# A change to a kernel

A Trainium2 kernel in Tile for eight cores. Each change is traced through the code before it is run; then its result is given, and at the end why.

## The inputs

From the reference program:

~~~python
kernel_name = 'mk_prb_d1_jaxref_r8_d7edf2'
_drawn_inputs = setup_float32
def setup_float32(seed: int=0):
    np.random.seed(seed)
    _w = jnp.asarray
    def _L0_attn_setup():
        import jax, jax.numpy as jnp
        import numpy as np
        B, S, E, H = (2, 256, 256, 16)
        D = E // H
        NEG = -1e+30
        def alibi_slopes(n_heads):
            return jnp.asarray(2.0 ** (-8.0 * np.arange(1, n_heads + 1) / n_heads), dtype=jnp.float32)
        key = jax.random.key(0)
        ks = jax.random.split(key, 5)
        sc = 0.02
        return {'x': jax.random.normal(ks[0], (B, S, E), dtype=jnp.float32), 'Wq': jax.random.normal(ks[1], (E, E), dtype=jnp.float32) * sc, 'Wk': jax.random.normal(ks[2], (E, E), dtype=jnp.float32) * sc, 'Wv': jax.random.normal(ks[3], (E, E), dtype=jnp.float32) * sc, 'Wo': jax.random.normal(ks[4], (E, E), dtype=jnp.float32) * sc, 'bo': jnp.zeros((E,), dtype=jnp.float32)}
    _L0_attn_in = _L0_attn_setup()
    def _L0_ffn_setup():
        import jax, jax.numpy as jnp
        import numpy as np
        TOP_K = 2
        key = jax.random.key(0)
        ks = jax.random.split(key, 4)
        G, S, F, E, H = (4, 256, 256, 8, 256)
        return {'x': jax.random.normal(ks[0], (G, S, F), dtype=jnp.float32), 'router_logits': jax.random.normal(ks[1], (F, E), dtype=jnp.float32) * 0.02, 'gating_einsum': jax.random.normal(ks[2], (E, 2, H, F), dtype=jnp.float32) * 0.02, 'linear': jax.random.normal(ks[3], (E, H, F), dtype=jnp.float32) * 0.02, 'per_expert_scale': jnp.ones((E,), dtype=jnp.float32), 'router_scale': jnp.ones((F,), dtype=jnp.float32)}
    _L0_ffn_in = _L0_ffn_setup()
    _d = {'L0_attn_x': _L0_attn_in['x'], 'L0_attn_Wq': _L0_attn_in['Wq'], 'L0_attn_Wk': _L0_attn_in['Wk'], 'L0_attn_Wv': _L0_attn_in['Wv'], 'L0_attn_Wo': _L0_attn_in['Wo'], 'L0_attn_bo': _L0_attn_in['bo'], 'L0_ffn_router_logits': _L0_ffn_in['router_logits'], 'L0_ffn_gating_einsum': _L0_ffn_in['gating_einsum'], 'L0_ffn_linear': _L0_ffn_in['linear'], 'L0_ffn_per_expert_scale': _L0_ffn_in['per_expert_scale'], 'L0_ffn_router_scale': _L0_ffn_in['router_scale']}
    _x0 = _d['L0_attn_x']
    _d['L0_attn_x'] = jax.random.normal(jax.random.fold_in(jax.random.key(0), 1), (4, 1024, 256), dtype=_x0.dtype)
    del _x0
    return _d
def setup_float32(seed=0):
    import zlib
    import numpy as np
    out = dict(_drawn_inputs(seed))
    spreads = {'L0_attn_bo': (0.0, 0.1),
     'L0_ffn_per_expert_scale': (1.0, 0.6),
     'L0_ffn_router_scale': (1.0, 0.6)}
    factors = {'L0_attn_Wq': 8.0,
     'L0_attn_Wk': 8.0,
     'L0_attn_Wv': 3.573,
     'L0_attn_Wo': 3.581,
     'L0_ffn_router_logits': 5.078,
     'L0_ffn_gating_einsum': 4.379,
     'L0_ffn_linear': 4.382}
    for name, (base, spread) in spreads.items():
        noise = np.random.default_rng([zlib.crc32(name.encode()), seed]).standard_normal(out[name].shape)
        drawn = base * np.exp(spread * noise) if base else spread * noise
        out[name] = jnp.asarray(drawn.astype(out[name].dtype))
    for name, factor in factors.items():
        out[name] = (out[name] * factor).astype(out[name].dtype)
    return out
def setup_inputs():
    return {k: jnp.asarray(v).astype(jnp.bfloat16) for k, v in setup_float32(0).items()}
~~~

## The kernel

This version passes the check below.

~~~python
import numpy as np
import ml_dtypes
import concourse.bass as bass
from concourse import mybir
BF = mybir.dt.bfloat16
F32 = mybir.dt.float32
ACT = mybir.ActivationFunctionType
OP = mybir.AluOpType
AX = mybir.AxisListType
PE = mybir.EngineType.PE
ACTE = mybir.EngineType.Activation
NH = 16
NSTEEP = 4
LAST = 3
TOK = np.concatenate([np.arange(0, 128, 2), np.arange(1, 128, 2)])
def input_shard_spec():
    return {"L0_attn_x": (("core_a", "core_b"), None, None)}
def _alibi_factors():
    a = 2.0 ** (-8.0 * np.arange(1, NH + 1) / NH) / 4.0
    tok = (np.arange(8)[None, :] * 128 + TOK[:, None]).astype(np.float64)
    f = np.zeros((128, 8, 28), np.float32)
    for h in range(NSTEEP):
        for v in range(4):
            f[:, :, h * 4 + v] = np.exp(np.minimum(a[h] * (tok - (256 * v + 128)), 60.0))
    for h in range(NSTEEP, NH):
        f[:, :, 12 + h] = np.exp(a[h] * (tok - 512))
    return f
def _masks():
    m = np.zeros((2, 128, 64), np.float32)
    for par in range(2):
        m[par] = TOK[:, None] <= 2 * np.arange(64)[None, :] + par
    return np.concatenate([m, m], axis=2).astype(ml_dtypes.bfloat16)
def _relative():
    tok = (np.arange(8)[:, None] * 128 + TOK[None, :]).reshape(-1)
    r = tok[None, None, :] - 768.0 - 2 * np.arange(128)[None, :, None] - np.arange(2)[:, None, None]
    return np.where(r <= 0, r, -1e30).astype(np.float32)
def _slot(h, j):
    return h * 4 + j if h < NSTEEP else 12 + h
def kernel(tc, ins, outs):
    nc = tc.nc
    out = outs[0]
    x = ins["L0_attn_x"]
    rm = np.stack([(np.arange(128) % 32) < 16, (np.arange(128) % 32) >= 16], axis=1).astype(np.float32)
    c32 = np.concatenate([_alibi_factors().reshape(128, 224), np.tile(np.arange(8.0), (128, 1)), rm], axis=1)
    c32_dram = nc.inline_tensor(np.ascontiguousarray(c32, dtype=np.float32), name="consts32")
    m_dram = nc.inline_tensor(_masks(), name="causal_m")
    c16 = np.eye(128).astype(ml_dtypes.bfloat16)
    i_dram = nc.inline_tensor(c16, name="ident_c")
    rel_dram = nc.inline_tensor(_relative(), name="alibi_rel")
    w_scr = nc.dram_tensor("w_scr", (8, 512), BF)
    with tc.sbuf_pool(name="sb", bufs=1) as sb, tc.sbuf_pool(name="work", bufs=2) as wk, \
            tc.psum_pool(name="psS", bufs=3) as psS, tc.psum_pool(name="psG", bufs=1) as psG, \
            tc.psum_pool(name="psC", bufs=1) as psC:
        DVE = mybir.EngineType.DVE
        manual = tc.manual_schedule()
        manual.__enter__()
        xn_ = sb.tile([128, 8, 256], BF, name="xnat")
        xv = x[0].rearrange("(c p two) e -> p c two e", p=128, two=2)
        def load_x(eng, c):
            eng.dma_start(out=xn_[:, 2 * c:2 * c + 2, :], in_=xv[:, c])
        load_x(nc.sync, 0)
        load_x(nc.scalar, 1)
        load_x(nc.scalar, 3)
        load_x(nc.sync, 2)
        eps_t = sb.tile([128, 2], F32, name="eps_t")
        zer = sb.tile([128, 512], BF, name="zer")
        nc.vector.memset(zer[:], 0.0)
        nc.vector.memset(eps_t[:, 0:1], 1e-5)
        nc.vector.memset(eps_t[:, 1:2], 256e-11)
        nc.scalar.preload_act_table_set("natural_log_exp_and_others")
        ones = sb.tile([128, 128], BF, name="ones")
        c16t = sb.tile([128, 128], BF, name="c16t")
        nc.sync.dma_start(out=c16t[:], in_=i_dram[:, :])
        ident = c16t[:, 0:128]
        wk_ = sb.tile([128, 2, 256], BF, name="wkk")
        wq_ = sb.tile([128, 2, 256], BF, name="wqq")
        wv_ = sb.tile([128, 2, 256], BF, name="wvv")
        wo_ = sb.tile([128, 2, 256], BF, name="woo")
        def load_w(t_, n):
            nc.sync.dma_start(out=t_[:], in_=ins[n].rearrange("(k p) d -> p k d", p=128))
        load_w(wk_, "L0_attn_Wk")
        load_w(wq_, "L0_attn_Wq")
        par = nc.partition_id(engines=[mybir.EngineType.SP, DVE]) % 2
        c32t = sb.tile([128, 234], F32, name="c32t")
        nc.sync.dma_start(out=c32t[:], in_=c32_dram[:, :])
        load_w(wv_, "L0_attn_Wv")
        ff = c32t[:, 0:224].rearrange("p (t s) -> p t s", t=8)
        iota8 = c32t[:, 224:232]
        rmask = c32t[:, 232:234]
        msk = sb.tile([128, 128], BF, name="msk")
        nc.sync.dma_start(out=msk[:], in_=m_dram[bass.ds(par, 1)].rearrange("o p j -> (o p) j"))
        wr = sb.tile([128, 2, 8], BF, name="wr")
        nc.gpsimd.dma_start(out=wr[:], in_=ins["L0_ffn_router_logits"].rearrange("(k p) e -> p k e", p=128))
        rs = sb.tile([128, 2, 1], BF, name="rs")
        nc.gpsimd.dma_start(out=rs[:], in_=ins["L0_ffn_router_scale"].rearrange("(k p o) -> p k o", p=128, o=1))
        pes = sb.tile([128, 8], BF, name="pes")
        nc.gpsimd.dma_start(out=pes[:], in_=ins["L0_ffn_per_expert_scale"][:].partition_broadcast(128))
        xrT = sb.tile([128, 2, 1024], BF, name="xrT")
        for h in range(2):
            nc.sync.dma_start_transpose(out=xrT[:, :, 512 * h:512 * h + 512], in_=x[0, 512 * h:512 * h + 512, :])
        wg = sb.tile([128, 8, 2, 512], BF, name="wg")
        ge = ins["L0_ffn_gating_einsum"]
        def load_gates(e):
            nc.sync.dma_start_transpose(out=wg[:, e], in_=ge[e].rearrange("two h f -> (two h) f"))
        for e in range(5):
            load_gates(e)
        pwarm = psS.tile([128, 1024], F32, name="pwarm", tag="S")
        for i in range(9):
            nc.tensor.matmul(pwarm[:, 0:512], zer[:, 0:128], zer[:], start=True, stop=True)
        PB = {0: [sb.tile([128, 1024], BF, name=f"P0_{i}") for i in range(4)],
              1: [sb.tile([128, 1024], BF, name=f"P1_{i}") for i in range(8)],
              2: [sb.tile([128, 1024], BF, name=f"P2_{i}") for i in range(6)]}
        Vf_ = sb.tile([128, 8, 520], BF, name="V")
        V = Vf_[:, :, 0:504].rearrange("p t (s d) -> p t s d", d=18)
        nc.gpsimd.memset(ones[:], 1.0)
        for b in PB[0]:
            nc.gpsimd.memset(b[:].rearrange("p (a c) -> p a c", c=256)[:, :, 0:64], 0.0)
        nc.gpsimd.memset(Vf_[:, 2:8, 0:288], 0.0)
        nc.gpsimd.memset(Vf_[:, :, 504:520], 0.0)
        st6 = sb.tile([128, 8, 6], F32, name="st6")
        mv = sb.tile([128, 8, 2], F32, name="mv")
        sd = sb.tile([128, 8], F32, name="sd")
        srt = sb.tile([128, 8], F32, name="srt")
        xnn = sb.tile([128, 8, 256], BF, name="xnn")
        xT = sb.tile([128, 2, 1024], BF, name="xT")
        xoT = sb.tile([128, 2, 512], BF, name="xoT")
        KT = sb.tile([128, 2, 1024], BF, name="KT")
        KR = sb.tile([128, 2, 1024], BF, name="KR")
        QT = sb.tile([128, 2, 2, 512], BF, name="QT")
        QR = sb.tile([128, 2, 2, 512], BF, name="QR")
        def stats(c):
            a, b = 2 * c, 2 * c + 1
            nc.vector.bn_stats(st6[:, a, :], xn_[:, a, :])
            nc.vector.bn_stats(st6[:, b, :], xn_[:, b, :])
            nc.vector.bn_aggr(mv[:, a, :], st6[:, a, :])
            nc.vector.bn_aggr(mv[:, b, :], st6[:, b, :])
        def rstd(c):
            cs = slice(2 * c, 2 * c + 2)
            nc.scalar.activation(sd[:, cs], mv[:, cs, 1], ACT.Ln, bias=eps_t[:, 0:1])
            nc.scalar.activation(sd[:, cs], sd[:, cs], ACT.Exp, scale=-0.5)
        def lnorm(c):
            for t in (2 * c, 2 * c + 1):
                nc.vector.tensor_scalar(xnn[:, t, :], xn_[:, t, :], mv[:, t, 0:1], sd[:, t:t + 1], OP.subtract, OP.mult)
        pts = {}
        def trans(c):
            if c % 2:
                pt = psS.tile([128, 2, 1024], BF, name="pt1", tag="S")[:, :, 0:256]
            else:
                pt = psG.tile([128, 2, 256], BF, name="pt", tag="g")[:]
            pts[c] = pt
            for t in range(2):
                for k in range(2):
                    nc.tensor.transpose(pt[:, k].rearrange("p (s t i) -> p t s i", t=2, i=64)[:, t], xnn[:, 2 * c + t, k * 128:k * 128 + 128], ident)
        def trans_out(c):
            nc.scalar.activation(xT[:, :, 256 * c:256 * c + 256], pts[c], ACT.Copy)
        def own(c):
            nc.vector.tensor_copy(
                xoT[:, :, 128 * c:128 * c + 128].rearrange("p k (t i) -> p k t i", i=64),
                xT[:, :, 256 * c:256 * c + 256].rearrange("p k (t i) -> p k t i", i=128)[:, :, :, bass.ds(par * 64, 64)])
        pks, pqs = {}, {}
        def heat(dst, n):
            for _ in range(n):
                nc.tensor.matmul(dst, zer[:, 0:128], zer[:], start=True, stop=True, skip_group_check=True)
        def k_mm(c, hot=0):
            if c < 2:
                pk = psS.tile([128, 1024], F32, name="pk", tag="S")[:, 0:512]
            else:
                pk = psG.tile([128, 512], F32, name="pk3", tag="g")[:]
            pks[c] = pk
            heat(pk, hot)
            for g in range(2):
                for k in range(2):
                    nc.tensor.matmul(pk[:, g * 256:(g + 1) * 256], wk_[:, k, g * 128:(g + 1) * 128], xT[:, k, 256 * c:256 * c + 256], start=(k == 0), stop=(k == 1), skip_group_check=True)
        def q_mm(c):
            cs = slice(128 * c, 128 * c + 128)
            w = 128 if c < 2 else 256
            if c < 3:
                pqs[c] = psC.tile([128, 2, w], F32, name="pq", tag="c")
            pq = pqs[min(c, 2)][:, :, 128 * (c // 3):128 * (c // 3) + 128]
            for g in range(2):
                for k in range(2):
                    nc.tensor.matmul(pq[:, g], wq_[:, k, g * 128:(g + 1) * 128], xoT[:, k, cs], start=(k == 0), stop=(k == 1), skip_group_check=True)
        def q_out(c):
            w = 128 if c < 2 else 256
            nc.vector.tensor_tensor(
                QT[:, :, :, 128 * c:128 * c + w], pqs[c][:].unsqueeze(2).broadcast_to((128, 2, 2, w)),
                rmask.unsqueeze(1).unsqueeze(3).broadcast_to((128, 2, 2, w)), OP.mult)
        def k_out(c):
            pk = pks[c].rearrange("p (g n) -> p g n", g=2)
            if c < 2:
                nc.scalar.activation(KT[:, :, 256 * c:256 * c + 256], pk, ACT.Copy)
            else:
                nc.vector.tensor_copy(KT[:, :, 256 * c:256 * c + 256], pk)
        def vals(c, hot=0):
            pv = (psG if c else psC).tile([128, 2, 256], F32, name="pv", tag="g" if c else "c")
            heat(pv[:].rearrange("p u n -> p (u n)"), hot)
            for u in range(2):
                t = 2 * c + u
                for k in range(2):
                    nc.tensor.matmul(pv[:, u, :], xT[:, k, t * 128:(t + 1) * 128], wv_[:, k], start=(k == 0), stop=(k == 1), skip_group_check=True)
            nc.vector.tensor_tensor(
                V[:, 2 * c:2 * c + 2, 16:28, 0:16], pv[:, :, 64:256].rearrange("p t (h d) -> p t h d", d=16),
                ff[:, 2 * c:2 * c + 2, 16:28].unsqueeze(3).broadcast_to((128, 2, 12, 16)), OP.mult)
            for u in range(2):
                t = 2 * c + u
                nc.vector.tensor_tensor(
                    V[:, t, 0:16, 0:16].rearrange("p (h v) d -> p h v d", v=4)[:, :, c:4],
                    pv[:, u, 0:64].rearrange("p (h d) -> p h d", d=16).unsqueeze(2).broadcast_to((128, 4, 4 - c, 16)),
                    ff[:, t, 0:16].rearrange("p (h v) -> p h v", v=4)[:, :, c:4].unsqueeze(3).broadcast_to((128, 4, 4 - c, 16)), OP.mult)
        wr2 = sb.tile([128, 2, 2, 8], BF, name="wr2")
        lg = sb.tile([128, 4, 8], F32, name="lg")
        mx = sb.tile([128, 4, 8], F32, name="mx")
        th = sb.tile([128, 4], F32, name="th")
        w_bf = sb.tile([128, 8, 4], BF, name="w_bf")
        rsf = sb.tile([128, 2], F32, name="rsf")
        wrf = sb.tile([128, 2, 8], F32, name="wrf")
        cm = sb.tile([128, 8], F32, name="cm")
        def split_weights():
            nc.gpsimd.tensor_copy(wr2[:, :, 0], wrf[:])
            nc.gpsimd.tensor_tensor(wr2[:, :, 1], wrf[:], wr2[:, :, 0], OP.subtract)
        def router_weights():
            pcs = psG.tile([128, 2, 8], F32, name="pcs", tag="g")
            for k in range(2):
                nc.tensor.matmul(pcs[:], ones[:], wr2[:, k], start=(k == 0), stop=(k == 1))
            nc.vector.tensor_reduce(cm[:], pcs[:].rearrange("p two e -> p e two"), AX.X, OP.add)
            nc.vector.scalar_tensor_tensor(wrf[:], cm[:].unsqueeze(1).broadcast_to((128, 2, 8)), -1.0 / 256, wrf[:], OP.mult, OP.add)
            split_weights()
        oh = sb.tile([128, 2, 4, 8], F32, name="oh")
        pr = sb.tile([128, 2, 4], F32, name="pr")
        def router():
            pl = psG.tile([128, 4, 2, 2, 8], F32, name="pl", tag="g")
            for t in range(8):
                for k in range(2):
                    nc.tensor.matmul(pl[:, t // 2, t % 2], xrT[:, k, 256 * (t // 2) + t % 2:256 * (t // 2) + 256:2], wr2[:, k], start=(k == 0), stop=(k == 1), skip_group_check=True)
            lga = sb.tile([128, 4, 16], F32, name="lga")
            nc.vector.tensor_reduce(lga[:].rearrange("p c (t e) -> p c t e", e=8), pl[:].rearrange("p c t two e -> p c t e two"), AX.X, OP.add)
            nc.vector.tensor_copy(lg[:], lga[:, :, bass.ds(par * 8, 8)])
        def router_top():
            ix = sb.tile([128, 4, 8], mybir.dt.uint32, name="ix")
            for t in range(4):
                nc.vector.max(mx[:, t], lg[:, t])
            for t in range(4):
                nc.vector.max_index(ix[:, t], mx[:, t], lg[:, t])
            nc.vector.tensor_tensor(th[:], mx[:, :, 0], mx[:, :, 1], OP.subtract)
            nc.vector.tensor_tensor(th[:], th[:], srt[:].rearrange("p (c two) -> p c two", two=2)[:, :, bass.ds(par, 1)].rearrange("p c o -> p (c o)"), OP.mult)
            ixf = sb.tile([128, 4, 2], F32, name="ixf")
            nc.vector.tensor_copy(ixf[:], ix[:, :, 0:2])
            for s in range(2):
                nc.vector.tensor_tensor(oh[:, s], ixf[:, :, s].unsqueeze(2).broadcast_to((128, 4, 8)), iota8.unsqueeze(1).broadcast_to((128, 4, 8)), OP.is_equal)
        def router_gates():
            nc.scalar.activation(pr[:, 1], th[:], ACT.Exp, scale=-1.0)
        def router_out():
            nc.vector.tensor_scalar(pr[:, 0], pr[:, 1], 1.0, None, OP.add)
            nc.vector.reciprocal(pr[:, 0], pr[:, 0])
            nc.vector.tensor_tensor(pr[:, 1], pr[:, 1], pr[:, 0], OP.mult)
            nc.vector.tensor_tensor(oh[:], oh[:], pr[:].unsqueeze(3).broadcast_to((128, 2, 4, 8)), OP.mult)
            nc.vector.tensor_tensor(oh[:, 0], oh[:, 0], oh[:, 1], OP.add)
            nc.vector.tensor_tensor(w_bf[:].rearrange("p e c -> p c e"), oh[:, 0], pes[:].unsqueeze(1).broadcast_to((128, 4, 8)), OP.mult)
        wb = sb.tile([128, 8, 512], BF, name="wb")
        def weights_out():
            pw = psG.tile([32, 128], BF, name="pw", tag="g")
            nc.tensor.transpose(pw[:], w_bf[:].rearrange("p e c -> p (e c)"), ident)
            wT = sb.tile([32, 128], BF, name="wT")
            nc.vector.tensor_copy(wT[:], pw[:])
            nc.sync.dma_start(out=w_scr[:, :].rearrange("e (c n) -> (e c) n", n=128), in_=wT[:])
        def wb_load():
            for q in range(2):
                nc.sync.dma_start(out=wb[:, 4 * q:4 * q + 4], in_=w_scr[4 * q:4 * q + 4, :].partition_broadcast(128))
        gg = sb.tile([128, 16, 512], BF, name="gg")
        hh = sb.tile([128, 16, 512], BF, name="hh")
        def gate_half(u, half, direct=False):
            e, m = u // 2, u % 2
            c0 = 256 * half + 128 * m
            pg = psG.tile([128, 512], F32, name="pg", tag="g")
            for k in range(2):
                nc.tensor.matmul(pg[:], wg[:, e, k, c0:c0 + 128], xoT[:, k], start=(k == 0), stop=(k == 1))
            if half:
                nc.vector.tensor_tensor(hh[:, u], pg[:], wb[:, e], OP.mult)
                if direct:
                    nc.vector.tensor_tensor(hh[:, u], hh[:, u], gg[:, u], OP.mult)
            elif direct:
                nc.scalar.activation(gg[:, u], pg[:], ACT.Gelu_apprx_tanh)
            else:
                nc.vector.tensor_copy(gg[:, u], pg[:])
        def gelu_batch(a, b, eng):
            nc.scalar.activation(gg[:, a:b], gg[:, a:b], ACT.Gelu_apprx_tanh)
            eng.tensor_tensor(hh[:, a:b], hh[:, a:b], gg[:, a:b], OP.mult)
        pca = sb.tile([128, 4, 16, 18], F32, name="pca")
        good = sb.tile([128, 4], F32, name="good")
        every = [sb.tile([128, 8, 256], BF, name=f"every{j}") for j in range(4)]
        fin = [sb.tile([128, 256], BF, name=f"fin{j}") for j in range(4)]
        outv = out.rearrange("b (j p two) f -> j p b (two f)", p=128, two=2)
        count = {0: 0, 1: 0, 2: 0}
        def s_pair(j, pair, hot=0):
            w = (256, 512, 768, 1024)[j]
            tiles_, streams = [], []
            for heads in pair:
                ps = psS.tile([128, 1024], F32, name="ps", tag="S")
                if not tiles_:
                    heat(ps[:, 0:512], hot)
                tiles_.append(ps)
                banks = ([], [])
                for i, h in enumerate(heads):
                    b = i * w
                    for t in [2 * j + 1, 2 * j] + list(range(2 * j)):
                        o, q0 = b + 256 + 128 * t, 128 * j
                        if t == 2 * j:
                            o = b + 128
                        elif t > 2 * j:
                            o, q0 = b + 64, 128 * j + 64
                        banks[o // 512].append((ps, h, t, o, q0))
                streams += banks
            for i in range(max(map(len, streams))):
                for q in streams:
                    for ps, h, t, o, q0 in q[i:i + 1]:
                        n = 128 * (j + 1) - q0
                        g, qd, hp = h // 8, (h % 8) // 2, h % 2
                        kk, qq = KT, QT
                        if j >= 2 and o >= 512:
                            kk, qq, qd = KR, QR, (qd + 2) % 4
                        r = slice(32 * qd, 32 * qd + 32)
                        nc.tensor.matmul(ps[:, o:o + n], kk[r, g, t * 128:(t + 1) * 128], qq[r, g, hp, q0:q0 + n], start=True, stop=True, skip_group_check=True)
            return tiles_
        def s_exp(j, heads, ps, eng):
            kind = min(j, 2)
            P = PB[kind][count[kind] % len(PB[kind])]
            count[kind] += 1
            w = (256, 512, 768, 1024)[j]
            nh = len(heads)
            Pv = P[:, 0:nh * w].rearrange("p (a b) -> p a b", b=w)
            Sv = ps[:, 0:nh * w].rearrange("p (a b) -> p a b", b=w)
            nc.scalar.activation(Pv[:, :, 64:w], Sv[:, :, 64:w], ACT.Exp, scale=0.25)
            eng.tensor_tensor(Pv[:, :, 64:192], Pv[:, :, 64:192], msk[:].unsqueeze(1).broadcast_to((128, nh, 128)), OP.mult)
            return P
        st = {}
        def start_acc(j):
            pc = psC.tile([128, 16, 32], F32, name="pc", tag="c")
            nc.tensor.matmul(pc[:].rearrange("p h d -> p (h d)"), zer[:, 0:128], zer[:], start=True, stop=False, skip_group_check=True)
            st[j] = pc
        def pv_tile(j, heads, P):
            if j not in st:
                start_acc(j)
            w = (256, 512, 768, 1024)[j]
            for i, h in enumerate(heads):
                for t in range(2 * j + 2):
                    o = i * w + (256 + 128 * t if t < 2 * j else 128 if t == 2 * j else 0)
                    nc.tensor.matmul(st[j][:, h, :], P[:, o:o + 128], Vf_[:, t, 18 * _slot(h, j):18 * _slot(h, j) + 32], start=False, stop=(t == 2 * j + 1), skip_group_check=True)
        def norm(j):
            src = pca[:, j] if j != LAST else st[j][:]
            rc = wk.tile([128, 16], F32, name="rc")
            nc.vector.reciprocal(rc[:], src[:, :, 16])
            cn = wk.tile([128, 16, 16], BF, name="cn", bufs=4)
            nc.vector.tensor_tensor(cn[:], src[:, :, 0:16], rc[:].unsqueeze(2).broadcast_to((128, 16, 16)), OP.mult)
            if j == LAST:
                nc.vector.tensor_copy(pca[:, j, :, 16:18], st[j][:, :, 16:18])
            norms[j] = cn
        def check(j):
            ok = wk.tile([128, 3, 16], F32, name="ok")
            nc.vector.tensor_scalar(ok[:, 0], pca[:, j, :, 16], 1e-25, None, OP.is_ge)
            nc.vector.tensor_scalar(ok[:, 1], pca[:, j, :, 16], 1e30, None, OP.is_le)
            nc.vector.scalar_tensor_tensor(ok[:, 2], pca[:, j, :, 16], 1e30, pca[:, j, :, 17], OP.mult, OP.is_ge)
            nc.vector.tensor_reduce(good[:, j:j + 1], ok[:], AX.XY, OP.min)
        pos = {}
        def down(j, q):
            if q == 0:
                pos[j] = psG.tile([128, 256], F32, name="po", tag="g")
            for u in range(4 * q, 4 * q + 4):
                nc.tensor.matmul(pos[j][:], hh[:, u, j * 128:(j + 1) * 128], lin[:, u // 2, u % 2], start=(u == 0), stop=False, skip_group_check=True)
        cTs = {}
        def ctx_t(*js):
            pt = psC.tile([128, len(js), 2, 128], BF, name="ptc", tag="c")
            for i, j in enumerate(js):
                for k in range(2):
                    nc.tensor.transpose(pt[:, i, k], norms[j][:, 8 * k:8 * k + 8].rearrange("p h d -> p (h d)"), ident)
            cT = wk.tile([128, len(js), 2, 128], BF, name="cT", tag=f"cT{len(js)}")
            nc.vector.tensor_copy(cT[:], pt[:])
            for i, j in enumerate(js):
                cTs[j] = cT[:, i]
        def finish(j, cc, again=False):
            po = pos[j]
            for k in range(2):
                nc.tensor.matmul(po[:], cTs[j][:, k], wo_[:, k], start=False, stop=(k == 1), skip_group_check=True)
            nc.vector.tensor_tensor(fin[j][:, 0:256], po[:], xb[:, j], OP.add)
            cc.remote_dma_broadcast_einops(every[j][:], fin[j][:], remote_sem=cc.sems[j], repeat="R p f -> S p R f")
        def store(j, cc):
            cc.wait_inc(cc.sems[j], 16, acquire=[every[j][:]])
            nc.sync.dma_start(out=outv[j], in_=every[j][:].rearrange("p (b two) f -> p b (two f)", two=2))
        flags = sb.tile([128, 8, 2], BF, name="flags")
        mine = sb.tile([128, 2], BF, name="mine")
        nc.vector.memset(mine[:], 1.0)
        pairs = [(0, [[8 * g + 4 * i + q for q in range(4)] for i in range(2)]) for g in range(2)]
        pairs += [(1, [[8 * g + hp + 4 * i, 8 * g + hp + 4 * i + 2] for i in range(2)]) for g in range(2) for hp in range(2)]
        for j in (2, 3):
            pairs += [(j, [[8 * g + 4 * i + hp], [8 * g + 4 * i + hp + 2]]) for g in range(2) for i in range(2) for hp in range(2)]
        lin = sb.tile([128, 8, 2, 256], BF, name="lin")
        xo = sb.tile([128, 4, 256], BF, name="xown")
        bo_b = sb.tile([128, 256], BF, name="bo_b")
        xb = sb.tile([128, 4, 256], F32, name="xb")
        xov = x[0].rearrange("(j p two) e -> two p j e", two=2, p=128)
        pend, norms = [], {}
        def pv_one(i):
            n, Ps = pend[0]
            j, pair = pairs[n]
            pv_tile(j, pair[i], Ps[i])
            if i == 1:
                pend.pop(0)
                if n + 1 == len(pairs) or pairs[n + 1][0] != j:
                    if j == LAST:
                        norm(j)
                    else:
                        nc.vector.tensor_copy(pca[:, j], st[j][:, :, 0:18])
        after = {}
        def at(n, half, f, *a):
            after.setdefault((n, half), []).append(lambda: f(*a))
        def run(n, half):
            for f in after.get((n, half), []):
                f()
        def pair_s(n, hot=0):
            j, pair = pairs[n]
            eng = nc.vector if n == len(pairs) - 1 else nc.gpsimd
            pend.append((n, [s_exp(j, heads, ps, eng) for heads, ps in zip(pair, s_pair(j, pair, hot))]))
        def pair_step(n):
            pair_s(n)
            run(n, -1)
            ready = len(pend) > 1
            if ready:
                pv_one(0)
            run(n, 0)
            if ready:
                pv_one(1)
            run(n, 1)
        def late_loads():
            for e in range(5, 8):
                load_gates(e)
            nc.sync.dma_start(out=wo_[:], in_=ins["L0_attn_Wo"].rearrange("(k p) d -> p k d", p=128))
            nc.sync.dma_start(out=xo[:], in_=xov[bass.ds(par, 1)].rearrange("o p j e -> (o p) j e"))
            nc.sync.dma_start(out=bo_b[:], in_=ins["L0_attn_bo"][:].partition_broadcast(128))
        def roll_k():
            nc.sync.dma_start(out=KR[0:64], in_=KT[64:128])
            nc.sync.dma_start(out=KR[64:128], in_=KT[0:64])
        def roll_q():
            nc.sync.dma_start(out=QR[0:64, :, :, 256:512], in_=QT[64:128, :, :, 256:512])
            nc.sync.dma_start(out=QR[64:128, :, :, 256:512], in_=QT[0:64, :, :, 256:512])
        NA = 4
        def mid():
            def direct(i):
                u = NA + i
                big = psS.tile([128, 1024], F32, name="pgs", tag="S")
                pgs = [big[:, 0:512], big[:, 512:1024]]
                e, m = u // 2, u % 2
                for half in range(2):
                    c0 = 256 * half + 128 * m
                    for k in range(2):
                        nc.tensor.matmul(pgs[half], wg[:, e, k, c0:c0 + 128], xoT[:, k], start=(k == 0), stop=(k == 1))
                nc.scalar.activation(gg[:, u], pgs[0], ACT.Gelu_apprx_tanh)
                nc.vector.tensor_tensor(hh[:, u], pgs[1], wb[:, e], OP.mult)
                (nc.gpsimd if i in (2, 5, 7, 9) else nc.vector).tensor_tensor(hh[:, u], hh[:, u], gg[:, u], OP.mult)
            for i in range(12):
                direct(i)
                if i in (1, 3):
                    gate_half(2 + i // 2, 1)
                if i < 2:
                    pv_one(i)
                if i == 2:
                    norm(2)
                if i == 3:
                    ctx_t(0, 1, 2)
                if i in (1, 4):
                    gelu_batch(*((0, 2), (2, 4))[i // 4], nc.gpsimd)
        def prep():
            nc.gpsimd.tensor_copy(rsf[:], rs[:, :, 0])
            for k in range(2):
                nc.gpsimd.tensor_scalar(wrf[:, k], wr[:, k], rsf[:, k:k + 1], None, OP.mult)
            split_weights()
        def pv_pair():
            pv_one(0)
            pv_one(1)
        stats(0)
        rstd(0)
        stats(1)
        rstd(1)
        prep()
        nc.gpsimd.memset(V[:, :, :, 17], 1.0)
        for b in PB[1]:
            nc.gpsimd.memset(b[:].rearrange("p (a c) -> p a c", c=512)[:, :, 0:64], 0.0)
        for b in PB[2]:
            nc.gpsimd.memset(b[:, 0:64], 0.0)
        lnorm(0)
        trans(0)
        trans_out(0)
        lnorm(1)
        trans(1)
        trans_out(1)
        stats(2)
        own(0)
        k_mm(0)
        q_mm(0)
        own(1)
        k_out(0)
        q_out(0)
        rstd(2)
        lnorm(2)
        k_mm(1)
        q_mm(1)
        pair_s(0)
        q_out(1)
        k_out(1)
        stats(3)
        router_weights()
        rstd(3)
        trans(2)
        trans_out(2)
        lnorm(3)
        own(2)
        vals(0)
        nc.scalar.activation(srt[:], mv[:, :, 1], ACT.Ln, scale=256.0 * (1 + 1e-6), bias=eps_t[:, 1:2])
        nc.scalar.activation(srt[:], srt[:], ACT.Exp, scale=-0.5)
        pair_s(1)
        nc.gpsimd.tensor_copy(V[:, :, :, 16], ff)
        k_mm(2)
        trans(3)
        trans_out(3)
        k_out(2)
        pair_s(2, 1)
        own(3)
        k_mm(3, 1)
        k_out(3)
        roll_k()
        pair_s(3)
        q_mm(2)
        q_mm(3)
        q_out(2)
        roll_q()
        late_loads()
        vals(1)
        pair_s(4)
        pv_pair()
        pv_pair()
        pair_s(5)
        router()
        router_top()
        pv_pair()
        pair_s(6)
        router_gates()
        vals(2)
        pv_pair()
        pv_pair()
        pair_s(7)
        vals(3)
        pv_pair()
        pair_s(8)
        gate_half(0, 0)
        pv_pair()
        router_out()
        pair_s(9)
        gate_half(1, 0)
        pv_pair()
        pair_s(10)
        weights_out()
        wb_load()
        nc.sync.dma_start(out=lin[:], in_=ins["L0_ffn_linear"].rearrange("e (k p) f -> p e k f", p=128))
        pv_pair()
        gate_half(2, 0)
        pv_pair()
        norm(0)
        norm(1)
        at(11, 0, gate_half, 3, 0)
        at(12, 0, gate_half, 0, 1)
        at(13, 0, gate_half, 1, 1)
        for j in range(4):
            at(max(11, 10 + j), 1, lambda j=j: nc.gpsimd.tensor_tensor(xb[:, j], xo[:, j], bo_b[:], OP.add))
        for n in range(11, 14):
            pair_step(n)
        with tc.collective(replica_groups=[list(range(8))], shared_outs=[e_[:] for e_ in every] + [flags[:]], sems=5) as cc:
            for j in range(4):
                for q in range(4):
                    at(14 + 2 * j + q // 2, q % 2, down, j, q)
                if j < 3:
                    at(14 + 2 * j + 1, 1, finish, j, cc)
                    at(17 + j, 0, check, j)
            mid()
            for n in range(14, 22):
                pair_step(n)
            pv_one(0)
            pv_one(1)
            ctx_t(3)
            check(3)
            nc.vector.tensor_reduce(mine[:, 0:1], good[:], AX.X, OP.min)
            cc.remote_dma_broadcast_einops(flags[:], mine[:], remote_sem=cc.sems[4], repeat="R p f -> S p R f")
            finish(3, cc)
            for j in range(4):
                store(j, cc)
            cc.wait_inc(cc.sems[4], 16, acquire=[flags[:]])
        manual.__exit__(None, None, None)
        pf = psG.tile([1, 8], F32, name="pf", tag="g")
        nc.tensor.matmul(pf[:], ones[:, 0:1], flags[:, :, 0], start=True, stop=True)
        flag = sb.tile([1, 1], F32, name="flag")
        nc.vector.tensor_reduce(flag[:], pf[:], AX.X, OP.add)
        flagi = sb.tile([1, 1], mybir.dt.int32, name="flagi")
        nc.vector.tensor_copy(flagi[:], flag[:])
        fv = nc.values_load(flagi[0:1, 0:1], min_val=0, max_val=1024)
        with tc.If(fv < 1024):
            rel = sb.tile([128, 1024], F32, name="rel")
            nc.sync.dma_start(out=rel[:], in_=rel_dram[bass.ds(par, 1)].rearrange("o p j -> (o p) j"))
            Vf = sb.tile([128, 8, 16, 18], BF, name="Vf")
            nc.gpsimd.memset(Vf[:], 1.0)
            for t in range(8):
                pv = psG.tile([128, 256], F32, name="pvf", tag="g")
                for k in range(2):
                    nc.tensor.matmul(pv[:], xT[:, k, t * 128:(t + 1) * 128], wv_[:, k], start=(k == 0), stop=(k == 1))
                nc.vector.tensor_copy(Vf[:, t, :, 0:16], pv[:].rearrange("p (h d) -> p h d", d=16))
            with tc.collective(replica_groups=[list(range(8))], shared_outs=[e_[:] for e_ in every], sems=4) as cc:
                for j in range(4):
                    start_acc(j)
                    n = 256 * (j + 1)
                    for h in range(16):
                        g, hp = h // 8, h % 2
                        r = slice(16 * (h % 8 - hp), 16 * (h % 8 - hp) + 32)
                        ps = psS.tile([128, 1024], F32, name="psf", tag="S")
                        for c in range(0, n, 512):
                            m = min(512, n - c)
                            nc.tensor.matmul(ps[:, c:c + m], QT[r, g, hp, 128 * j:128 * j + 128], KT[r, g, c:c + m], start=True, stop=True)
                        sc = wk.tile([128, 1024], F32, name="sc", bufs=1)
                        nc.vector.scalar_tensor_tensor(sc[:, 0:n], rel[:, 768 - 256 * j:1024], float(2.0 ** (-(h + 1) / 2)), ps[:, 0:n], OP.mult, OP.add)
                        mxr = wk.tile([128, 2], F32, name="mxr")
                        nc.vector.tensor_reduce(mxr[:, 0:1], sc[:, 0:n], AX.X, OP.max)
                        nc.vector.tensor_scalar(mxr[:, 1:2], mxr[:, 0:1], -0.25, None, OP.mult)
                        Pq = wk.tile([128, 1024], BF, name="Pq", bufs=1)
                        nc.scalar.activation(Pq[:, 0:n], sc[:, 0:n], ACT.Exp, scale=0.25, bias=mxr[:, 1:2])
                        ptq = psG.tile([128, 1024], BF, name="ptq", tag="g")
                        for t in range(n // 128):
                            nc.tensor.transpose(ptq[:, t * 128:t * 128 + 128], Pq[:, t * 128:t * 128 + 128], ident)
                        Pk = wk.tile([128, 1024], BF, name="Pk", bufs=1)
                        nc.vector.tensor_copy(Pk[:, 0:n], ptq[:, 0:n])
                        for t in range(n // 128):
                            nc.tensor.matmul(st[j][:, h, 0:18], Pk[:, t * 128:t * 128 + 128], Vf[:, t, h, :], start=False, stop=(t == n // 128 - 1), skip_group_check=True)
                    if j != LAST:
                        nc.vector.tensor_copy(pca[:, j], st[j][:, :, 0:18])
                    norm(j)
                    for q in range(4):
                        down(j, q)
                    ctx_t(j)
                    finish(j, cc, again=True)
                for j in range(4):
                    store(j, cc)
~~~

## The check

Each version is built for the chip and then run in the instruction-level simulator with its race detector on. The run must end, and the outputs must be finite and agree with the reference within bounds. A version can fail by a data race, a semaphore race, a deadlock, NaN or inf, wrong values, a read of memory that it has not written, or a refusal by the build. The simulator fills memory that was never written with NaN and refuses most reads of bytes that still belong to an earlier tile. Tile gives a tile its slot at its first write; tiles of one tag take their slots in the order in which the code first writes them, while other ready work may be reordered; a deadlock over slots is found when the kernel is built.

## Change 1, to the kernel above

~~~diff
--- before.py
+++ after.py
@@ -109,7 +109,7 @@
             nc.tensor.matmul(pwarm[:, 0:512], zer[:, 0:128], zer[:], start=True, stop=True)
         PB = {0: [sb.tile([128, 1024], BF, name=f"P0_{i}") for i in range(4)],
               1: [sb.tile([128, 1024], BF, name=f"P1_{i}") for i in range(8)],
-              2: [sb.tile([128, 1024], BF, name=f"P2_{i}") for i in range(6)]}
+              2: [sb.tile([128, 1024], BF, name=f"P2_{i}") for i in range(8)]}
         Vf_ = sb.tile([128, 8, 520], BF, name="V")
         V = Vf_[:, :, 0:504].rearrange("p t (s d) -> p t s d", d=18)
         nc.gpsimd.memset(ones[:], 1.0)
@@ -540,33 +540,33 @@
         router()
         router_top()
         pv_pair()
+        router_gates()
         pair_s(6)
-        router_gates()
-        vals(2)
+        router_out()
         pv_pair()
         pv_pair()
         pair_s(7)
-        vals(3)
-        pv_pair()
-        pair_s(8)
-        gate_half(0, 0)
-        pv_pair()
-        router_out()
-        pair_s(9)
-        gate_half(1, 0)
-        pv_pair()
-        pair_s(10)
+        pv_pair()
         weights_out()
         wb_load()
         nc.sync.dma_start(out=lin[:], in_=ins["L0_ffn_linear"].rearrange("e (k p) f -> p e k f", p=128))
-        pv_pair()
-        gate_half(2, 0)
+        vals(2)
+        pair_s(8)
+        vals(3)
+        pair_s(9)
+        pv_pair()
+        gate_half(0, 0)
+        pv_pair()
+        pair_s(10)
+        gate_half(1, 0)
         pv_pair()
         norm(0)
         norm(1)
-        at(11, 0, gate_half, 3, 0)
-        at(12, 0, gate_half, 0, 1)
-        at(13, 0, gate_half, 1, 1)
+        at(11, 0, gate_half, 2, 0)
+        at(12, 0, gate_half, 3, 0)
+        at(13, 0, gate_half, 0, 1)
+        at(13, 1, gate_half, 1, 1)
+        at(11, 1, pv_pair)
         for j in range(4):
             at(max(11, 10 + j), 1, lambda j=j: nc.gpsimd.tensor_tensor(xb[:, j], xo[:, j], bo_b[:], OP.add))
         for n in range(11, 14):
~~~

### Trace

1. Hunks in order.
 - `PB[2]` grows from 6 to 8 tiles of [128,1024] BF, adding 4096 bytes per partition in pool `sb`.
 - `router_gates()` moves ahead of `pair_s(6)` (ACT, `pr`), and `router_out()` moves to just after it (`oh`, `w_bf`).
 - `weights_out()`, `wb_load()` and the `lin` load move to after the pv of pair 5 (tag "g", `w_scr`, `wb`).
 - `vals(2)`, `vals(3)` move later (tag "g", `V` tiles 4 to 7).
 - pv of pairs 6 and 7 comes after `pair_s(9)`, and gates 0 and 1 shift.
 - The hooks shift: gate halves at 11, 12 and 13, plus `at(11, 1, pv_pair)`.

2. Space. Sizes are per partition, small tiles padded to 32 bytes.
 - `xnat` to `pes`: 4096+32+1024+512+4096+960+256+96 = 11072.
 - `xrT` 4096 and `wg` 16384 give 31552.
 - `PB` 8192+16384+16384 gives 72512; `V` 8320 gives 80832.
 - Statistics 320 give 81152. `xnn`, `xT`, `xoT`, `KT`, `KR`, `QT`, `QR` add 26624: 107776.
 - Router tiles 64+480+288+416 give 109024; `wb` and `wT` 8448 give 117472.
 - `gg` and `hh` 32768 give 150240; `pca` and `good` 4640 give 154880.
 - `every` and `fin` 18432, `flags` and `mine` 64 give 173376.
 - `lin` 8192, `xo` 2048, `bo_b` 512, `xb` 4096 give 188224.
 - `flag`, `flagi` 64, `rel` 4096, `Vf` 4608 give 196992.
 - Pool `work`: `rc` 128, `cn` 2048, `ok` 384, `cT3` 3072, `cT1` 1024, `sc` 4096, `mxr` 64, `Pq` and `Pk` 4096 make 14912.
 - The total is 211904. The Trainium skill's SBUF page gives about 208 KiB usable, 212992 bytes. It fits with about 1,000 bytes left, a thin margin if the builder reserves more.

3. Does the ring of P buffers overwrite something still to be read? Each j=2 pair takes two of eight, so pair n reuses the buffers of pair n-4. Pairs 6 to 9 take 0 to 7 before any pv of them; six buffers would have failed here. `pair_s(10)` reuses pair 6, whose pv is written earlier. Pair 11 reuses 7, also done; 12 reuses 8, done before `norm(0)`; 13 reuses 9, done in step 11; 14 reuses 10, done by the hook. Columns 0:64 of the two new buffers are zeroed, because the memset reads `for b in PB[2]`. Closed.

4. `pend` by hand. After `pair_s(4)`, two `pv_pair` calls take 0 and 1, then 2; after `pair_s(6)`, 3 and 4; after `pair_s(7)`, 5. That last call meets `pairs[n + 1][0] != j` and copies `st[1]` to `pca`. After `pair_s(9)`: 6 and 7. After `pair_s(10)`: 8. So `pend` holds 9 and 10. `pair_step(11)` adds 11, does both halves of 9 and pops; then the hook's `pv_pair` does 10. Step 12 does 11, step 13 does 12, and 13 is left for `mid()`, where `if i < 2: pv_one(i)` finishes it before `norm(2)`. The count balances.

5. Do the moved `vals` come in time? j=2 reads `V` for t up to 5, first at pv of pair 6; `vals(2)` stands before `pair_s(8)`. j=1 reads only t below 4, from `vals(0)` and `vals(1)`. Tiles 6 and 7 are read first by j=3, after `vals(3)`. Slots v=2 are filled for c up to 2 by `[:, :, c:4]`; the 32-column reads into neighbouring slots find values or the early memsets. Closed.

6. Tag slots. `pw`, each `pv` and each `pg` in psG are written and read within one function, so none of these outlives the next first write of a "g" tile. In psC, `st[2]` starts at pv of pair 6, after the copy of `st[1]`; `vals(2)` and `vals(3)` use psG, since c is nonzero. The score tiles `ps` in psS are read by their own `s_exp` in the same call. Every new wait points to code written earlier, so in-order queues have no cycle.

7. Router chain. `router_top` writes `th` before `router_gates` reads it; `router_out` follows with `pr[:, 1]`; `weights_out` follows `w_bf`. `nc.sync` writes `w_scr` from `wT`, and `wb_load` reads it in the same sequence as before. Is a DRAM ordering lost, since one queue does not order a DMA's read after an earlier DMA's write? The producer and consumer lines are unchanged and adjacent, and Tile generates the semaphores for that dependency. Readers of `wb` begin at step 13, later than the load.

8. Gates. `gg` 0 and 1 are written before step 11, 2 and 3 at steps 11 and 12. `hh` 0 and 1 are written at step 13, halves 0 and 1. `mid()` writes `hh` 2 and 3 at i=1 and 3, and batches (0,2) at i=1 and (2,4) at i=4 find all operands. Each half happens once.

9. Forecast: no ordering or value fault was found. The riskiest new access is `pair_s(9)` filling P buffers 6 and 7 with pair 6 still unread, closed by `range(8)`. The residual doubt is the SBUF margin of about 1,000 bytes, which would show as a refused build. A pass is expected.

Verdict before the run: it passes the check (chance of passing: 85 in 100).

### Result

The version passed the check.

## Why change 1 passed

A near version deadlocked:

~~~text
concourse.bass_interp.DeadlockException: Deadlock detected!
Tile ptc_1015 (needed by I-1016, InstMatmult from kernel.py::374) is waiting for a slot of tag 'c' of pool 'psC' (bufs=1); all of that tag's slots are held by pc_772.
If the tiles on a line above must be live at the same time, raise bufs= for their tag or give some of them another tag.
Core 0, ins I-1017, InstMatmult from kernel.py::374 deadlocked waiting for instruction I-1016, InstMatmult from kernel.py::374 to start in instruction I-1017
Core 0, ins I-1018, InstMatmult from kernel.py::374 deadlocked waiting for instruction I-1016, InstMatmult from kernel.py::374 to start in instruction I-1018
[cut]
~~~

From that version to this one:

~~~diff
--- before.py
+++ after.py
@@ -567,4 +567,5 @@
         at(13, 0, gate_half, 0, 1)
         at(13, 1, gate_half, 1, 1)
+        at(11, 1, pv_pair)
         for j in range(4):
             at(max(11, 10 + j), 1, lambda j=j: nc.gpsimd.tensor_tensor(xb[:, j], xo[:, j], bo_b[:], OP.add))
~~~

The tightest place is the single psC slot of tag "c" in `mid()`. `ctx_t(0, 1, 2)` at `i == 3` needs it for `ptc`, so `st[2]`, a `pc` tile, must have had its last read, the copy `nc.vector.tensor_copy(pca[:, j], st[j][:, :, 0:18])` that `pv_one` issues after pair 13.

After `pair_s(10)`, `pend` holds 9 and 10. With `at(11, 1, pv_pair)`, step 11 does 9 and 10, steps 12 and 13 do 11 and 12, and the two `pv_one(i)` calls in `mid()` do 13 and make the copy. `norm(2)` and `ctx_t` follow.

Without the hook, steps 11 to 13 do 9, 10 and 11, and `mid()` does 12. Pair 13 waits for `pair_step(14)`, written after `ctx_t`. The transposes then need a slot that `pc_772` holds. By the code that tile is `st[2]`, the only accumulator begun and not yet copied out there, and its last matmuls and the copy after them wait behind the transposes. The message gives the wait and the holder: `ptc_1015` waits, "all of that tag's slots are held by pc_772". `norm(2)` would also read `pca[:, 2]` before that copy (not run).

The rule is from code and message: with `bufs=1`, the old tile's last access must come before the next tile's first write.

On a chip. No chip run of this version is shown, and a pass in the simulator leaves that open.

The trace in hindsight. The forecast was right. Step 4 decided it: its count leaves 13 for `mid()`, which "finishes it before `norm(2)`". Recounted, 6 and 7 go after `pair_s(9)`, 8 after `pair_s(10)`, 9 and 10 at step 11, 11 and 12 at the next two, 13 in `mid()`. Step 6 follows `st[2]` only to its start and never sets `ptc` against its release, and step 9 names the P ring as riskiest instead. The bytes recount to 211904, leaving about 1,000; the pass settles that the build finds room. Step 7 rests on Tile ordering the `w_scr` store and load.

To carry over. When work is shifted between steps that drain a pending list one entry at a time, recount the entries left at the point where the accumulator's only PSUM slot passes to another tile of its tag.
